# A change to a kernel

A Trainium2 kernel in raw Bass. Each change is traced through the code before it is run; then its result is given, and at the end why.

## The inputs

From the reference program:

~~~python
kernel_name = 'mk_early_fusion_d1_tok_img1024_r4_fcc297'
~~~

The reference program's inputs, by name, type and shape:

~~~text
x: float32 [32, 96, 96, 3]
txt: float32 [32, 77, 256]
L0_tok_W: float32 [256, 768]
L0_tok_b: float32 [256]
L0_attn_Wq: float32 [256, 256]
L0_attn_Wk: float32 [256, 256]
L0_attn_Wv: float32 [256, 256]
L0_attn_Wo: float32 [256, 256]
L0_ffn_phi_w: float32 [2048, 256]
L0_ffn_phi_b: float32 [2048]
L0_ffn_expert_w: float32 [64, 256, 256]
L0_ffn_expert_b: float32 [64, 256]
~~~

## The kernel

This version passes the check below. Parts that the changes do not touch are left out, as marked.

~~~python
import numpy as np
import concourse.bass as bass
from concourse import mybir
from contextlib import ExitStack
F32 = mybir.dt.float32
F32R = mybir.dt.float32r
ALU = mybir.AluOpType
ACT = mybir.ActivationFunctionType
AX_X = mybir.AxisListType.X
BATCH, PATCHES, WORDS, C = 32, 36, 77, 256
T = PATCHES + WORDS
TOKENS = BATCH * T
PDIM = 16 * 16 * 3
KP = PDIM // 128
KC = C // 128
HEADS, DH = 16, 16
EXPERTS, SLOTS = 64, 32
E = EXPERTS * SLOTS
EB = E // 128
# ... lines 20 to 25 left out
FULL_TILES = TOKENS // 128
TAIL = TOKENS - FULL_TILES * 128
TILES = FULL_TILES + 1
TG = 4
# ... lines 30 to 40 left out
def val(n):
    return n if isinstance(n, int) else n.k * n.per + n.rest
def head_of(g, j):
    return 8 * (g // 2) + 2 * j + g % 2
def embed(nc, patches, wt, bias_row, emb, loads):
    tiles = BATCH * PATCHES // 128
    with ExitStack() as ctx:
        sb = lambda name, shape, dt=F32: ctx.enter_context(nc.sbuf_tensor(f"embed_{name}", shape, dt))
        sem = lambda name: ctx.enter_context(nc.semaphore(f"embed_{name}"))
# ... lines 50 to 54 left out
        acc = [ctx.enter_context(nc.psum_tensor(f"embed_acc{i}", [128, C], F32)) for i in range(2)]
# ... lines 56 to 89 left out
        def _(pe):
            pe.wait_ge(w_in, 16)
            for t in range(tiles):
# ... lines 93 to 95 left out
                for k in range(KP):
                    last = nc.tensor.matmul(acc[t % 2][:], px[:, t % 2, k, :], wt_sb[:, k, :],
# ... lines 98 to 107 left out
def attend(nc, emb, txt, rope_cos, rope_sin, ident, wqk, wv, wo, h2):
    (wqk_hi, wqk_lo), (wv_hi, wv_lo), (wo_hi, wo_lo) = wqk, wv, wo
    with ExitStack() as ctx:
        sb = lambda name, shape, dt=F32: ctx.enter_context(nc.sbuf_tensor(f"attend_{name}", shape, dt))
        pb = lambda name, shape: ctx.enter_context(nc.psum_tensor(f"attend_{name}", shape, F32))
        sem = lambda name: ctx.enter_context(nc.semaphore(f"attend_{name}"))
# ... lines 114 to 120 left out
        xn = [sb(f"xn{i}", [T, C]) for i in range(2)]
        xt_hi = [sb(f"xt_hi{i}", [128, KC, T], F32R) for i in range(2)]
        xt_lo = [sb(f"xt_lo{i}", [128, KC, T], F32R) for i in range(2)]
# ... lines 124 to 138 left out
        p_turn = [pb(f"p_turn{i}", [128, 4, T]) for i in range(2)]
# ... lines 140 to 149 left out
        stats_ok, mv_ok, xn_ok = sem("stats_ok"), sem("mv_ok"), sem("xn_ok")
        var_ok, rstd_ok = sem("var_ok"), sem("rstd_ok")
        xt_ps_ok, xt_hi_ok, xt_lo_ok = sem("xt_ps_ok"), sem("xt_hi_ok"), sem("xt_lo_ok")
# ... lines 153 to 172 left out
        def _(sp):
            sp.dma_start(cos[:], rope_cos).then_inc(tables_in, 16)
            sp.dma_start(sin[:], rope_sin).then_inc(tables_in, 16)
            def load(dst, ld, b, par):
                sp.dma_start(dst[par][0:PATCHES, :], emb[bass.ds(val(b * PATCHES), PATCHES), :]).then_inc(ld[par], 16)
                sp.dma_start(dst[par][PATCHES:T, :], txt[bass.ds(val(b * WORDS), WORDS), :]).then_inc(ld[par], 16)
            for b in range(2):
                load(h_in, h_ld, b, b)
            def step(b, half, par, projects, turns, scores, finishes):
                if projects:
                    sp.wait_ge(xn_ok, val(b + 3))
                    if not isinstance(b, int) or b + 4 < BATCH:
                        load(h_in, h_ld, b + 4, par)
                if scores:
                    if not isinstance(b, int) or b >= 2:
                        sp.wait_ge(h2_ok, val(b - 1))
                    load(h_res, hr_ld, b, par)
                if finishes:
                    sp.wait_ge(h2_ok, val(b))
                    sp.dma_start(h2[bass.ds(val((b - 1) * T), T), :], h_out[1 - par][:]).then_inc(h2_out[1 - par], 16)
# ... lines 193 to 202 left out
        def _(dve):
# ... lines 204 to 225 left out
            def step(b, half, par, projects, turns, scores, finishes):
# ... lines 227 to 249 left out
                if projects:
# ... lines 251 to 256 left out
                    for e in range(2):
                        last = nc.vector.tensor_tensor(
# ... lines 259 to 286 left out
        def _(pool):
            pool.wait_ge(consts, 3)
            def step(b, half, par, projects, turns, scores, finishes):
                if projects:
                    pool.wait_ge(mv_ok, val(b + 3))
                    nc.gpsimd.tensor_tensor(mv[:, 1:2], mv[:, 1:2], eps[:], ALU.add).then_inc(var_ok, 1)
                    pool.wait_ge(var_ok, val(b + 3))
                    if not isinstance(b, int) or b >= -1:
                        pool.wait_ge(xn_ok, val(b + 2))
                    nc.gpsimd.tensor_tensor(rstd[:], mv[:, 1:2], power[:], ALU.pow).then_inc(rstd_ok, 1)
                    pool.wait_ge(rope_ok, val(b + 3))
                    if not isinstance(b, int) or b >= -1:
                        pool.wait_ge(hi_ok, val(2 * (b + 2)))
                    nc.gpsimd.tensor_tensor(turned[:], rope_a[:], rope_b[:], ALU.add).then_inc(turned_ok, 1)
                    for s, slot in ((0, 2), (1, 1)):
                        pool.wait_ge(hi_ok, val(2 * (b + 2) + s + 1))
                        nc.gpsimd.tensor_tensor(stack[par][:, s, :, slot * DH:(slot + 1) * DH].bitcast(F32R),
                                                turned[:, s * HEADS:(s + 1) * HEADS, :],
                                                stack[par][:, s, :, 0:DH], ALU.subtract).then_inc(lo_ok, 1)
# ... lines 306 to 308 left out
        def _(act):
            act.wait_ge(consts, 3)
            def exp_group(b, g):
                act.wait_ge(sub_ok, val(GROUPS * b + g + 1))
                nc.scalar.activation(prob[g % 2][:], prob[g % 2][:], ACT.Exp, scale=DH ** -0.5).then_inc(exp_ok, 1)
            def keep_prob_t(b, g):
# ... lines 315 to 317 left out
                nc.scalar.activation(prob_t[g % 2][:], p_turn[g % 2][0:T], ACT.Copy).then_inc(pt_ok, 1)
            def keep_qkt(b, par, n):
# ... lines 320 to 323 left out
                nc.scalar.activation(dst[:, 4 * (n % 2):4 * (n % 2) + 4, 0:T], p_turn[n % 2][:], ACT.Copy).then_inc(qkt_ok, 1)
            def step(b, half, par, projects, turns, scores, finishes):
# ... lines 326 to 328 left out
                if projects:
                    act.wait_ge(xt_ps_ok, val(b + 3))
                    if not isinstance(b, int) or b >= 0:
                        act.wait_ge(v_ps_ok, val(b + 1))
                    nc.scalar.activation(xt_hi[par][:], xt_ps, ACT.Copy).then_inc(xt_hi_ok, 1)
# ... lines 334 to 345 left out
                if turns:
# ... lines 347 to 351 left out
                    nc.scalar.activation(vp[1 - par][:, :, 0:DH], p_v[:, 0, :].rearrange("p (h d) -> p h d", d=DH),
                                         ACT.Copy).then_inc(v_ok, 1)
                if projects:
# ... lines 355 to 357 left out
                    for s, step_ in ((0, 1), (1, 2)):
                        dst = stack[par][:, s].rearrange("p h (r d) -> p h r d", d=DH)[:, :, 0:step_ + 1:step_, :]
                        src = turned[:, s * HEADS:(s + 1) * HEADS, :].unsqueeze(2).broadcast_to([T, HEADS, 2, DH])
                        nc.scalar.activation(dst.bitcast(F32R), src, ACT.Copy).then_inc(hi_ok, 1)
                if finishes:
# ... lines 363 to 365 left out
                    nc.scalar.activation(ont_hi[:], xt_ps, ACT.Copy).then_inc(ont_hi_ok, 1)
                if scores:
# ... lines 368 to 370 left out
                    nc.scalar.activation(ot_sb[:], p_ot[:], ACT.Copy).then_inc(ot_ok, 1)
            steps(act, step)
        @block.tensor
        def _(pe):
            pe.wait_ge(consts, 3)
            def score(b, par, g):
# ... lines 377 to 379 left out
                for j in range(GH):
                    h = head_of(g, j)
                    last = nc.tensor.matmul(p_score[g % 2][:, j, :], qt[par][base:base + 3 * DH, h // 2, 0:T],
                                            kt[par][base:base + 3 * DH, h // 2, :], start=True, stop=True)
                last.then_inc(score_ok, 1)
            def turn_probs(b, g):
                pe.wait_ge(exp_ok, val(GROUPS * b + g + 1))
                for j in range(GH):
                    last = nc.tensor.transpose(p_turn[g % 2][0:T, j, :], prob[g % 2][:, j, :], ident[0:T, 0:T])
                last.then_inc(pt_ps_ok, 1)
            def weigh_values(b, par, g):
                pe.wait_ge(pt_ok, val(GROUPS * b + g + 1))
                for j in range(GH):
                    last = nc.tensor.matmul(p_ot[32 * j:32 * j + 32, g, :], vp[par][:, head_of(g, j), :],
                                            prob_t[g % 2][:, j, :], start=True, stop=True)
                last.then_inc(pv_ok, 1)
            def turn_qk(b, par, n):
                for i in range(4):
                    hp = 4 * (n % 2) + i
                    last = nc.tensor.transpose(p_turn[n % 2][:, i, :],
                                               stack[1 - par][:, n // 2, 2 * hp:2 * hp + 2, :], ident[0:T, 0:T])
                last.then_inc(qkt_ps_ok, 1)
            def split_product(out, hi, lo, w_hi, w_lo):
                n = 0
                for a, w in ((hi, w_hi), (hi, w_lo), (lo, w_hi)):
                    for k in range(KC):
                        last = nc.tensor.matmul(out, a[:, k, :], w[:, k, :], start=n == 0, stop=n == 3 * KC - 1)
                        n += 1
                return last
            def step(b, half, par, projects, turns, scores, finishes):
# ... lines 410 to 414 left out
                if projects:
                    pe.wait_ge(xn_ok, val(b + 3))
                    if not first or b >= -1:
                        pe.wait_ge(xt_lo_ok, val(b + 2))
                    if not first or b >= 2:
                        pe.wait_ge(ont_lo_ok, val(b - 1))
                    for k in range(KC):
                        last = nc.tensor.transpose(xt_ps[:, k, :], xn[par][:, 128 * k:128 * k + 128], ident[0:T, 0:T])
                    last.then_inc(xt_ps_ok, 1)
# ... lines 424 to 429 left out
                if projects:
                    pe.wait_ge(xt_lo_ok, val(b + 3))
                    if not first or b >= -1:
                        pe.wait_ge(rope_ok, val(b + 2))
                    split_product(p_qk[:], xt_hi[par], xt_lo[par], wqk_hi, wqk_lo).then_inc(qk_ok, 1)
# ... lines 435 to 452 left out
                if turns:
# ... lines 454 to 463 left out
                    split_product(p_v[:, 0, :], xt_hi[1 - par], xt_lo[1 - par], wv_hi, wv_lo).then_inc(v_ps_ok, 1)
                if finishes:
                    pe.wait_ge(ot_ok, val(b))
                    if projects:
                        pe.wait_ge(xt_lo_ok, val(b + 3))
                    for g in range(GROUPS):
                        last = nc.tensor.transpose(p_misc[0:T, 128 * g:128 * g + 128], ot_sb[:, g, :], ident[:, :])
                    last.then_inc(o_ps_ok, 1)
                    pe.wait_ge(on_ok, val(b))
                    for k in range(KC):
                        last = nc.tensor.transpose(xt_ps[:, k, :], on[:].rearrange("p g j d -> p (g j d)")[:, 128 * k:128 * k + 128],
                                                   ident[0:T, 0:T])
                    last.then_inc(ont_ps_ok, 1)
# ... lines 477 to 481 left out
def dispatch(nc, h2, phi, slot_bias, ident, xacc, ct_out):
    phi_hi, phi_lo = phi
    bias_rows, bias_ones = slot_bias
    with ExitStack() as ctx:
        sb = lambda name, shape, dt=F32: ctx.enter_context(nc.sbuf_tensor(f"dispatch_{name}", shape, dt))
        pb = lambda name, shape: ctx.enter_context(nc.psum_tensor(f"dispatch_{name}", shape, F32))
        sem = lambda name: ctx.enter_context(nc.semaphore(f"dispatch_{name}"))
        RING = 2 * TG
        h_t = [sb(f"h_t{i}", [128, C]) for i in range(2)]
        xn = [sb(f"xn{i}", [128, C]) for i in range(2)]
        x = [sb(f"x{i}", [128, C]) for i in range(RING)]
        stats, mv, rstd, power = sb("stats", [128, 6]), sb("mv", [128, 2]), sb("rstd", [128, 1]), sb("power", [128, 1])
        eps = sb("eps", [128, 1])
        xt_hi, xt_lo = sb("xt_hi", [128, KC, 128], F32R), sb("xt_lo", [128, KC, 128], F32R)
        dmax, cmax = sb("dmax", [128, EXPERTS]), sb("cmax", [128, SLOTS])
        dsum, csum = sb("dsum", [128, 2, EXPERTS]), sb("csum", [128, 2, SLOTS])
        disp = [sb(f"disp{i}", [128, EXPERTS, SLOTS]) for i in range(RING)]
        comb = [sb(f"comb{i}", [128, EXPERTS, SLOTS]) for i in range(2)]
        ct = [sb(f"ct{i}", [128, EB, 128]) for i in range(2)]
        logits = pb("logits", [128, EXPERTS, SLOTS])
        p_turn = [pb(f"p_turn{i}", [128, 4, 128]) for i in range(2)]
        p_sum = [pb(f"p_sum{i}", [128, 2, C]) for i in range(2)]
        NB = 4
        XB = EXPERTS // NB
        bank = lambda c: slice(c * XB, (c + 1) * XB)
        consts = sem("consts")
        h_ld, ct_st = [sem("h_ld0"), sem("h_ld1")], [sem("ct_st0"), sem("ct_st1")]
        stats_ok, mv_ok, var_ok, rstd_ok, x_ok = sem("stats_ok"), sem("mv_ok"), sem("var_ok"), sem("rstd_ok"), sem("x_ok")
        xt_ps_ok, xt_hi_ok, xt_lo_ok = sem("xt_ps_ok"), sem("xt_hi_ok"), sem("xt_lo_ok")
        logit_ok, dmax_ok, dsub_ok, cmax_ok, csub_ok = sem("logit_ok"), sem("dmax_ok"), sem("dsub_ok"), sem("cmax_ok"), sem("csub_ok")
        dexp_ok, cexp_ok, dsum_ok, csum_ok = sem("dexp_ok"), sem("cexp_ok"), sem("dsum_ok"), sem("csum_ok")
        drec_ok, crec_ok, disp_ok, comb_ok = sem("drec_ok"), sem("crec_ok"), sem("disp_ok"), sem("comb_ok")
        kept_ok = sem("kept_ok")
        ct_ps_ok, ct_ok, sum_ok, acc_ok = sem("ct_ps_ok"), sem("ct_ok"), sem("sum_ok"), sem("acc_ok")
        block = ctx.enter_context(nc.Block())
        UNITS = EB // 2
# ... lines 518 to 524 stand in the diff
                    step(Count(k, RING, c), lambda n, c=c: Count(k, TG, (c + n) // 2), c, 128)
# ... lines 526 to 531 stand in the diff
            if not static(t):
                return [(2 * t - UNITS + i, PER * (c % TG) + i) for i in range(PER)]
            if t < TG:
                return []
            g = FULL_TILES // TG - 1 + t - FULL_TILES
            return [(UNITS * g + u, u) for u in range(UNITS)]
        @block.sync
        def _(sp):
            def load(t, par, rows=128):
                sp.dma_start(h_t[par][0:rows], h2[bass.ds(val(t * 128), rows), :]).then_inc(h_ld[par], 16)
            load(0, 0)
            load(1, 1)
            def store(t, par, rows):
                for q in range(4):
                    sp.wait_ge(ct_ok, val(4 * t + q + 1))
# ... lines 547 to 559 stand in the diff
            for t in range(-1, TG):
                step(t, None, t, 128)
            with sp.Fori(0, (FULL_TILES - 2 * TG) // TG) as k:
                for c in range(TG, 2 * TG):
                    step(Count(k, TG, c), None, c, 128)
            for t in range(FULL_TILES - TG, FULL_TILES + 2):
                step(t, None, t, 128)
            sp.wait_ge(ct_st[0], 64 * ((TILES + 1) // 2))
            sp.wait_ge(ct_st[1], 64 * (TILES // 2))
        @block.vector
        def _(dve):
            for i in range(2):
                nc.vector.memset(xacc[:, i * EB // 2:(i + 1) * EB // 2, :], 0.0).then_inc(acc_ok, 1)
            nc.vector.memset(eps[:], EPS)
            nc.vector.memset(power[:], -0.5).then_inc(consts, 1)
            dve.wait_ge(acc_ok, 2)
            def norm(n, par, xc, rows, half):
                dve.wait_ge(h_ld[par], val(16 * (half + 1)))
                nc.vector.bn_stats(stats[0:rows], h_t[par][0:rows]).then_inc(stats_ok, 1)
                dve.drain()
                nc.vector.bn_aggr(mv[0:rows], stats[0:rows]).then_inc(mv_ok, 1)
            def norm_end(n, par, xc, rows):
                dve.wait_ge(rstd_ok, val(n + 1))
                if not static(n) or n >= 2:
                    dve.wait_ge(kept_ok, val(n - 1))
                    dve.wait_ge(xt_ps_ok, val(n - 1))
                nc.vector.tensor_scalar(xn[xc % 2][0:rows], h_t[par][0:rows], mv[0:rows, 0:1], rstd[0:rows],
                                        ALU.subtract, ALU.mult).then_inc(x_ok, 1)
            def keep_sum(s, u):
                dve.wait_ge(sum_ok, val(s + 1))
# ... lines 590 to 608 stand in the diff
                        dve.wait_ge(ct_ps_ok, val(4 * (t - 1)))
                    for b in range(NB):
# ... lines 611 to 652 stand in the diff
                    d = disp[c % RING][0:rows]
                    nc.gpsimd.tensor_tensor(d, d, dsum[0:rows, 1].unsqueeze(2).broadcast_to([rows, EXPERTS, SLOTS]),
                                            ALU.mult).then_inc(disp_ok, 1)
                    pool.wait_ge(crec_ok, val(t + 1))
                    m = comb[c % 2][0:rows]
                    nc.gpsimd.tensor_tensor(m, m, csum[0:rows, 1].unsqueeze(1).broadcast_to([rows, EXPERTS, SLOTS]),
                                            ALU.mult).then_inc(comb_ok, 1)
            steps(pool, step)
# ... lines 661 to 753 stand in the diff
                        for n_th, d in enumerate(tiles):
                            last = nc.tensor.matmul(p_sum[u % 2][:, i, :],
# ... lines 756 to 761 stand in the diff
        sb = lambda name, shape, dt=F32: ctx.enter_context(nc.sbuf_tensor(f"experts_{name}", shape, dt))
        pb = lambda name, shape: ctx.enter_context(nc.psum_tensor(f"experts_{name}", shape, F32))
        sem = lambda name: ctx.enter_context(nc.semaphore(f"experts_{name}"))
        RING = 8
        w = [sb(f"w{i}", [128, EPB, KC, C]) for i in range(RING)]
        eb = sb("eb", [128, EB, C])
        stats, mv, rstd = sb("stats", [128, EB, 6]), sb("mv", [128, EB, 2]), sb("rstd", [128, EB])
        power = sb("power", [128, EB])
        xs = sb("xs", [128, EB, C])
        xst = [sb(f"xst{i}", [128, KC, 128]) for i in range(2)]
        y = sb("y", [128, 2, C])
        p_t = [pb(f"p_t{i}", [128, KC, 128]) for i in range(2)]
        p_y = [pb(f"p_y{i}", [128, C]) for i in range(2)]
        eb_in, w_in = sem("eb_in"), [sem(f"w_in{i}") for i in range(RING)]
        clip_ok, stats_ok, mv_ok, var_ok, rstd_ok = sem("clip_ok"), sem("stats_ok"), sem("mv_ok"), sem("var_ok"), sem("rstd_ok")
        consts, norm_ok, tanh_ok, t_ps_ok, t_ok = sem("consts"), sem("norm_ok"), sem("tanh_ok"), sem("t_ps_ok"), sem("t_ok")
        y_ps_ok, y_ok, hi_ok, lo_ok = sem("y_ps_ok"), sem("y_ok"), sem("hi_ok"), sem("lo_ok")
        block = ctx.enter_context(nc.Block())
        @block.sync
        def _(sp):
            for j in range(EPB):
                sp.dma_start(eb[SLOTS * j:SLOTS * (j + 1)], ebias[j:j + 1].broadcast_to([SLOTS, EB, C])).then_inc(eb_in, 16)
            for i in range(EB):
                if i >= RING:
                    sp.wait_ge(y_ps_ok, i - RING + 1)
                sp.dma_start(w[i % RING][:], wexp[i]).then_inc(w_in[i % RING], 16)
        @block.vector
        def _(dve):
            nc.vector.memset(power[:], -0.5).then_inc(consts, 1)
            nc.vector.tensor_scalar(xacc[:], xacc[:], CLIP_LO, CLIP_HI, ALU.max, ALU.min).then_inc(clip_ok, 1)
            dve.wait_ge(clip_ok, 1)
            for i in range(EB):
                nc.vector.bn_stats(stats[:, i], xacc[:, i]).then_inc(stats_ok, 1)
            dve.wait_ge(stats_ok, EB)
            for i in range(EB):
                nc.vector.bn_aggr(mv[:, i], stats[:, i]).then_inc(mv_ok, 1)
            dve.wait_ge(rstd_ok, 1)
            for i in range(EB):
                nc.vector.tensor_scalar(xs[:, i], xacc[:, i], mv[:, i, 0:1], rstd[:, i:i + 1], ALU.subtract,
# ... lines 801 to 808 left out
        def _(pool):
            pool.wait_ge(consts, 1)
            pool.wait_ge(mv_ok, EB)
            nc.gpsimd.tensor_scalar(mv[:, :, 1], mv[:, :, 1], EPS, None, ALU.add).then_inc(var_ok, 1)
            pool.wait_ge(var_ok, 1)
            nc.gpsimd.tensor_tensor(rstd[:], mv[:, :, 1], power[:], ALU.pow).then_inc(rstd_ok, 1)
            for i in range(EB):
                pool.wait_ge(hi_ok, i + 1)
                nc.gpsimd.tensor_tensor(y_lo[:, i], y[:, i % 2], y_hi[:, i].bitcast(F32), ALU.subtract).then_inc(lo_ok, 1)
            pool.wait_ge(lo_ok, EB)
        @block.scalar
        def _(act):
# ... lines 821 to 823 left out
            for i in range(EB + 1):
                if i < EB:
# ... lines 826 to 828 left out
                    nc.scalar.activation(xst[i % 2][:], p_t[i % 2][:], ACT.Copy).then_inc(t_ok, 1)
                if i >= 1:
                    act.wait_ge(y_ok, i)
                    nc.scalar.activation(y_hi[:, i - 1], y[:, (i - 1) % 2], ACT.Copy).then_inc(hi_ok, 1)
        @block.tensor
        def _(pe):
            for i in range(EB + 1):
                if i < EB:
# ... lines 837 to 839 left out
                    for k in range(KC):
                        last = nc.tensor.transpose(p_t[i % 2][:, k], xs[:, i, 128 * k:128 * k + 128], ident[:, :])
                    last.then_inc(t_ps_ok, 1)
                if i >= 1:
                    n = i - 1
                    pe.wait_ge(t_ok, val(n + 1))
                    pe.wait_ge(w_in[n % RING], val(16 * (n // RING + 1)))
                    if n >= 2:
                        pe.wait_ge(y_ok, val(n - 1))
                    for k in range(KC):
                        for j in range(EPB):
                            last = nc.tensor.matmul(p_y[n % 2][SLOTS * j:SLOTS * (j + 1), :],
                                                    xst[n % 2][:, k, SLOTS * j:SLOTS * (j + 1)],
                                                    w[n % RING][:, j, k, :], start=k == 0, stop=k == KC - 1)
                    last.then_inc(y_ps_ok, 1)
def combine(nc, ct_in, h2, y_hi, y_lo, out):
    with ExitStack() as ctx:
        sb = lambda name, shape, dt=F32: ctx.enter_context(nc.sbuf_tensor(f"combine_{name}", shape, dt))
        sem = lambda name: ctx.enter_context(nc.semaphore(f"combine_{name}"))
        RING = 4
        raw = [sb(f"raw{i}", [128, EB, 128]) for i in range(RING)]
        h_t = [sb(f"h_t{i}", [128, C]) for i in range(RING)]
# ... lines 862 to 864 left out
        p_o = [ctx.enter_context(nc.psum_tensor(f"combine_p_o{i}", [128, C], F32)) for i in range(2)]
        ld, h_ld, st = [sem(f"ld{i}") for i in range(RING)], [sem(f"h_ld{i}") for i in range(RING)], [sem("st0"), sem("st1")]
        hi_ok, lo_ok, mm_ok, o_ok = sem("hi_ok"), sem("lo_ok"), sem("mm_ok"), sem("o_ok")
        block = ctx.enter_context(nc.Block())
        static = lambda t: isinstance(t, int)
        def steps(eng, step):
            for t in range(RING):
                step(t, 0, t, 128)
            with eng.Fori(0, FULL_TILES // RING - 1) as k:
                for c in range(RING):
                    step(Count(k, RING, RING + c), Count(k, 1, 1), c, 128)
            step(FULL_TILES, FULL_TILES // RING, 0, TAIL)
        @block.sync
        def _(sp):
            def step(t, turn, c, rows):
                if not static(t) or t >= RING:
                    sp.wait_ge(lo_ok, val(t - RING + 1))
                sp.dma_start(raw[c][:, :, 0:rows], ct_in[bass.ds(val(t * 128), 128), :, 0:rows]).then_inc(ld[c], 16)
                if not static(t) or t >= RING:
                    sp.wait_ge(o_ok, val(t - RING + 1))
                sp.dma_start(h_t[c][0:rows], h2[bass.ds(val(t * 128), rows), :]).then_inc(h_ld[c], 16)
            steps(sp, step)
        @block.scalar
        def _(act):
            def step(t, turn, c, rows):
                act.wait_ge(ld[c], val(16 * (turn + 1)))
                if not static(t) or t >= 2:
                    act.wait_ge(mm_ok, val(t - 1))
                nc.scalar.activation(hi[c % 2][:, :, 0:rows], raw[c][:, :, 0:rows], ACT.Copy).then_inc(hi_ok, 1)
            steps(act, step)
        @block.vector
        def _(dve):
# ... lines 897 to 902 left out
            def step(t, turn, c, rows):
                dve.wait_ge(hi_ok, val(t + 1))
                if not static(t) or t >= 2:
                    dve.wait_ge(mm_ok, val(t - 1))
                nc.vector.tensor_tensor(lo[c % 2][:, :, 0:rows], raw[c][:, :, 0:rows], hi[c % 2][:, :, 0:rows].bitcast(F32),
                                        ALU.subtract).then_inc(lo_ok, 1)
                if not static(t) or t >= 1:
                    finish(t - 1, turn if c else turn - 1, (c - 1) % RING, 128)
            steps(dve, step)
            finish(FULL_TILES, FULL_TILES // RING, 0, TAIL)
        @block.gpsimd
        def _(pool):
            def step(t, turn, c, rows):
                pool.wait_ge(o_ok, val(t + 1))
                pool.dma_start(out[bass.ds(val(t * 128), rows), :], o[c % 2][0:rows]).then_inc(st[c % 2], 16)
            steps(pool, step)
            pool.wait_ge(st[0], 16 * ((TILES + 1) // 2))
            pool.wait_ge(st[1], 16 * (TILES // 2))
        @block.tensor
        def _(pe):
            def step(t, turn, c, rows):
                pe.wait_ge(lo_ok, val(t + 1))
                if not static(t) or t >= 2:
                    pe.wait_ge(o_ok, val(t - 1))
                n = 0
                for a, y in ((hi, y_hi), (hi, y_lo), (lo, y_hi)):
                    for e in range(EB):
                        last = nc.tensor.matmul(p_o[c % 2][0:rows], a[c % 2][:, e, 0:rows], y[:, e, :],
                                                start=n == 0, stop=n == 3 * EB - 1)
                        n += 1
                last.then_inc(mm_ok, 1)
            steps(pe, step)
def program(nc, patches, txt, wt, tok_b, wqk, wv, wo, phi, phi_b, wexp, ebias, rope_cos, rope_sin, identity, out):
    emb = nc.dram_tensor("emb", (BATCH * PATCHES, C), F32, kind="Internal").ap()
    h2 = nc.dram_tensor("h2", (TOKENS, C), F32, kind="Internal").ap()
    ct = nc.dram_tensor("combine_t", (TILES * 128, EB, 128), F32, kind="Internal").ap()
    def parts(ctx, name, shape):
        return [ctx.enter_context(nc.sbuf_tensor(f"{name}_{part}", shape, F32R)) for part in ("hi", "lo")]
    with nc.sbuf_tensor("ident", [128, 128], F32) as ident, nc.sbuf_tensor("xacc", [128, EB, C], F32) as xacc:
        with ExitStack() as slots:
            phi_parts = parts(slots, "phi", [128, KC, E])
            bias_rows = slots.enter_context(nc.sbuf_tensor("bias_rows", [64, E], F32R))
            bias_ones = slots.enter_context(nc.sbuf_tensor("bias_ones", [64, 128], F32R))
            load_constants(nc, identity, ident, phi_b, bias_rows, bias_ones)
            with ExitStack() as projections:
                wqk_parts = parts(projections, "wqk", [128, KC, 2 * C])
                wv_parts = parts(projections, "wv", [128, KC, C])
                wo_parts = parts(projections, "wo", [128, KC, C])
                embed(nc, patches, wt, tok_b, emb, [(wqk, *wqk_parts), (wv, *wv_parts), (wo, *wo_parts),
                                                    (phi, *phi_parts)])
                attend(nc, emb, txt, rope_cos, rope_sin, ident, wqk_parts, wv_parts, wo_parts, h2)
            dispatch(nc, h2, phi_parts, (bias_rows, bias_ones), ident, xacc, ct)
        with ExitStack() as outputs:
            y_parts = parts(outputs, "y", [128, EB, C])
            experts(nc, xacc, wexp, ebias, ident, *y_parts)
            combine(nc, ct, h2, *y_parts, out)
def load_constants(nc, identity, ident, phi_b, bias_rows, bias_ones):
    with (nc.sbuf_tensor("bias_raw", [64, E], F32) as raw, nc.semaphore("in_ok") as in_ok,
          nc.semaphore("hi_ok") as hi_ok, nc.semaphore("zero_ok") as zero_ok, nc.semaphore("lo_ok") as lo_ok,
          nc.sbuf_tensor("bias_hi", [64, E], F32R) as hi, nc.Block() as block):
        @block.sync
        def _(sp):
            sp.dma_start(ident[:], identity).then_inc(in_ok, 16)
            sp.dma_start(raw[:], phi_b.broadcast_to([64, E])).then_inc(in_ok, 16)
        @block.vector
        def _(dve):
            nc.vector.memset(bias_rows[:].bitcast(F32), 0.0)
            nc.vector.memset(bias_ones[:].bitcast(F32), 1.0).then_inc(zero_ok, 1)
# ... lines 971 to 1009 left out
~~~

## The check

Each version is built for the chip and then run in the instruction-level simulator with its race detector on. The run must end, and the outputs must be finite and agree with the reference within bounds. A version can fail by a data race, a semaphore race, a deadlock, NaN or inf, wrong values, a read of memory that it has not written, or a refusal by the build. The simulator fills memory that was never written with NaN and refuses most reads of bytes that still belong to an earlier tile.

## Change 1, to the kernel above

~~~diff
--- before.py
+++ after.py
@@ -518,7 +518,7 @@
         PER = UNITS // TG
         def steps(eng, step):
             straight = lambda t: step(t, lambda n: (t + n) // 2, t, TAIL if t == FULL_TILES else 128)
-            for t in range(-1, TG):
+            for t in range(-2, TG):
                 straight(t)
             with eng.Fori(0, (FULL_TILES - TG) // RING) as k:
                 for c in range(TG, TG + RING):
@@ -526,6 +526,10 @@
             straight(FULL_TILES)
             straight(FULL_TILES + 1)
         static = lambda t: isinstance(t, int)
+        def flags(t):
+            if not static(t):
+                return True, True, True, 128
+            return 0 <= t < TILES, 0 <= t + 1 < TILES, t + 2 < TILES, TAIL if t + 1 == FULL_TILES else 128
         def products_of(n, xc):
             return PER * (n - xc % TG) - UNITS
         def sums(t, c):
@@ -547,13 +551,12 @@
                     sp.dma_start(ct_out[bass.ds(val(t * 128), 128), 4 * q:4 * q + 4, 0:rows],
                                  ct[par][:, 4 * q:4 * q + 4, 0:rows]).then_inc(ct_st[par], 16)
             def step(t, half, c, rows):
-                if not static(t) or t + 3 < TILES:
-                    if static(t) and t < 0:
-                        sp.wait_ge(x_ok, 1)
-                        load(2, 0)
+                if not static(t) or t + 3 <= TILES:
+                    sp.wait_ge(x_ok, val(t + 2))
+                    if not static(t) or t + 3 < TILES:
+                        load(t + 3, (c + 3) % 2, TAIL if static(t) and t + 3 == FULL_TILES else 128)
                     else:
-                        sp.wait_ge(x_ok, val(t + 2))
-                        load(t + 3, (c + 3) % 2, TAIL if static(t) and t + 3 == FULL_TILES else 128)
+                        load(0, TILES % 2)
                 if not static(t) or t >= 1:
                     store(t - 1, (c + 1) % 2,
                           TAIL if static(t) and t - 1 == FULL_TILES else 128)
@@ -590,19 +593,26 @@
                 nc.vector.tensor_tensor(xacc[:, 2 * u:2 * u + 2, :], p_sum[u % 2][:], xacc[:, 2 * u:2 * u + 2, :],
                                         ALU.add).then_inc(acc_ok, 1)
             def step(t, half, c, rows):
-                live = not static(t) or 0 <= t < TILES
-                more = not static(t) or t + 1 < TILES
-                nrows = TAIL if static(t) and t + 1 == FULL_TILES else 128
+                live, nxt, ahead, nrows = flags(t)
+                def dispatch_in(b):
+                    dve.wait_ge(logit_ok, val(NB * t + b + 1))
+                    nc.vector.reduce_max(dmax[0:rows, bank(b)], logits[0:rows, bank(b), :], AX_X).then_inc(dmax_ok, 1)
+                    dve.wait_ge(dmax_ok, val(NB * t + b + 1))
+                    if b == 0 and (not static(t) or t >= RING):
+                        dve.wait_ge(acc_ok, val(products_of(t, c) + 2))
+                    nc.vector.tensor_tensor(disp[c % RING][0:rows, bank(b), :], logits[0:rows, bank(b), :],
+                                            dmax[0:rows, bank(b)].unsqueeze(2).broadcast_to([rows, XB, SLOTS]),
+                                            ALU.subtract).then_inc(dsub_ok, 1)
                 if live:
-                    for b in range(NB):
-                        dve.wait_ge(logit_ok, val(NB * t + b + 1))
-                        nc.vector.reduce_max(dmax[0:rows, bank(b)], logits[0:rows, bank(b), :], AX_X).then_inc(dmax_ok, 1)
-                        dve.wait_ge(dmax_ok, val(NB * t + b + 1))
-                        if b == 0 and (not static(t) or t >= RING):
-                            dve.wait_ge(acc_ok, val(products_of(t, c) + 2))
-                        nc.vector.tensor_tensor(disp[c % RING][0:rows, bank(b), :], logits[0:rows, bank(b), :],
-                                                dmax[0:rows, bank(b)].unsqueeze(2).broadcast_to([rows, XB, SLOTS]),
-                                                ALU.subtract).then_inc(dsub_ok, 1)
+                    dispatch_in(0)
+                    dispatch_in(1)
+                if nxt:
+                    dve.wait_ge(xt_hi_ok, val(t + 2))
+                    nc.vector.tensor_tensor(xt_lo[:, :, 0:nrows], p_turn[0][:, 0:KC, 0:nrows],
+                                            xt_hi[:, :, 0:nrows].bitcast(F32), ALU.subtract).then_inc(xt_lo_ok, 1)
+                if live:
+                    dispatch_in(2)
+                    dispatch_in(3)
                     nc.vector.reduce_max(cmax[0:rows], logits[0:rows].rearrange("p n s -> p s n"), AX_X).then_inc(cmax_ok, 1)
                     dve.wait_ge(cmax_ok, val(t + 1))
                     if not static(t) or t >= 2:
@@ -611,42 +621,40 @@
                         nc.vector.tensor_tensor(comb[c % 2][0:rows, bank(b), :], logits[0:rows, bank(b), :],
                                                 cmax[0:rows].unsqueeze(1).broadcast_to([rows, XB, SLOTS]),
                                                 ALU.subtract).then_inc(csub_ok, 1)
-                if more:
-                    norm(t + 1, (c + 1) % 2, c + 1, nrows, half(1))
+                if ahead:
+                    norm(t + 2, c % 2, c + 2, 128 if not static(t) or t + 2 < FULL_TILES else TAIL, half(2))
                 if live:
                     dve.wait_ge(dexp_ok, val(2 * (t + 1)))
                     if not static(t) or t >= 1:
                         dve.wait_ge(disp_ok, val(t))
                     nc.vector.reduce_sum(dsum[0:rows, 0], disp[c % RING][0:rows], AX_X).then_inc(dsum_ok, 1)
-                if more:
-                    norm_end(t + 1, (c + 1) % 2, c + 1, nrows)
+                if ahead:
+                    norm_end(t + 2, c % 2, c + 2, 128)
                 if live:
                     dve.wait_ge(dsum_ok, val(t + 1))
                     nc.vector.reciprocal(dsum[0:rows, 1], dsum[0:rows, 0]).then_inc(drec_ok, 1)
+                for s, u in sums(t, c)[:PER]:
+                    keep_sum(s, u)
+                if live:
                     dve.wait_ge(cexp_ok, val(2 * (t + 1)))
                     if not static(t) or t >= 1:
                         dve.wait_ge(comb_ok, val(t))
                     nc.vector.reduce_sum(csum[0:rows, 0], comb[c % 2][0:rows].rearrange("p n s -> p s n"), AX_X).then_inc(csum_ok, 1)
                     dve.wait_ge(csum_ok, val(t + 1))
                     nc.vector.reciprocal(csum[0:rows, 1], csum[0:rows, 0]).then_inc(crec_ok, 1)
-                if more:
-                    dve.wait_ge(xt_hi_ok, val(t + 2))
-                    nc.vector.tensor_tensor(xt_lo[:, :, 0:nrows], p_turn[0][:, 0:KC, 0:nrows],
-                                            xt_hi[:, :, 0:nrows].bitcast(F32), ALU.subtract).then_inc(xt_lo_ok, 1)
-                for s, u in sums(t, c):
+                for s, u in sums(t, c)[PER:]:
                     keep_sum(s, u)
             steps(dve, step)
         @block.gpsimd
         def _(pool):
             pool.wait_ge(consts, 1)
             def step(t, half, c, rows):
-                live = not static(t) or 0 <= t < TILES
-                more = not static(t) or t + 1 < TILES
-                nrows = TAIL if static(t) and t + 1 == FULL_TILES else 128
-                if more:
-                    pool.wait_ge(mv_ok, val(t + 2))
+                live, nxt, ahead, nrows = flags(t)
+                if ahead:
+                    nrows = TAIL if static(t) and t + 2 == FULL_TILES else 128
+                    pool.wait_ge(mv_ok, val(t + 3))
                     nc.gpsimd.tensor_tensor(mv[0:nrows, 1:2], mv[0:nrows, 1:2], eps[0:nrows], ALU.add).then_inc(var_ok, 1)
-                    pool.wait_ge(var_ok, val(t + 2))
+                    pool.wait_ge(var_ok, val(t + 3))
                     nc.gpsimd.tensor_tensor(rstd[0:nrows], mv[0:nrows, 1:2], power[0:nrows], ALU.pow).then_inc(rstd_ok, 1)
                 if live:
                     pool.wait_ge(drec_ok, val(t + 1))
@@ -661,93 +669,74 @@
         @block.scalar
         def _(act):
             def step(t, half, c, rows):
-                live = not static(t) or 0 <= t < TILES
-                more = not static(t) or t + 1 < TILES
-                nrows = TAIL if static(t) and t + 1 == FULL_TILES else 128
-                two = lambda i: slice(2 * i * XB, 2 * (i + 1) * XB)
-                if live:
-                    for i in range(2):
-                        act.wait_ge(dsub_ok, val(NB * t + 2 * i + 2))
-                        d = disp[c % RING][0:rows, two(i), :]
-                        nc.scalar.activation(d, d, ACT.Exp).then_inc(dexp_ok, 1)
-                    for i in range(2):
-                        act.wait_ge(csub_ok, val(NB * t + 2 * i + 2))
-                        m = comb[c % 2][0:rows, two(i), :]
-                        nc.scalar.activation(m, m, ACT.Exp).then_inc(cexp_ok, 1)
-                if not static(t) or t >= 1:
-                    prow = TAIL if static(t) and t - 1 == FULL_TILES else 128
-                    for q in range(4):
-                        act.wait_ge(ct_ps_ok, val(4 * (t - 1) + q + 1))
-                        if q == 0 and (not static(t) or t >= 3):
-                            act.wait_ge(ct_st[(c + 1) % 2], val(64 * half(-1)))
-                        nc.scalar.activation(ct[(c + 1) % 2][:, 4 * q:4 * q + 4, 0:prow], p_turn[q % 2][:, :, 0:prow],
-                                             ACT.Copy).then_inc(ct_ok, 1)
-                if more:
-                    act.wait_ge(xt_ps_ok, val(t + 2))
-                    if not static(t) or t >= 0:
-                        act.wait_ge(logit_ok, val(NB * (t + 1)))
-                    nc.scalar.activation(xt_hi[:, :, 0:nrows], p_turn[0][:, 0:KC, 0:nrows], ACT.Copy).then_inc(xt_hi_ok, 1)
+                live, nxt, ahead, nrows = flags(t)
+                prow = TAIL if static(t) and t - 1 == FULL_TILES else 128
+                def exp_half(buf, before, done, i):
+                    act.wait_ge(before, val(NB * t + 2 * i + 2))
+                    part = buf[0:rows, 2 * i * XB:2 * (i + 1) * XB, :]
+                    nc.scalar.activation(part, part, ACT.Exp).then_inc(done, 1)
+                def keep_quarter(q):
+                    act.wait_ge(ct_ps_ok, val(4 * (t - 1) + q + 1))
+                    if q == 0 and (not static(t) or t >= 3):
+                        act.wait_ge(ct_st[(c + 1) % 2], val(64 * half(-1)))
+                    nc.scalar.activation(ct[(c + 1) % 2][:, 4 * q:4 * q + 4, 0:prow], p_turn[q % 2][:, :, 0:prow],
+                                         ACT.Copy).then_inc(ct_ok, 1)
                 if live:
                     act.wait_ge(x_ok, val(t + 1))
                     if not static(t) or t >= RING:
                         act.wait_ge(acc_ok, val(products_of(t, c) + 2))
                     nc.scalar.activation(x[c % RING][0:rows], xn[c % 2][0:rows], ACT.Copy).then_inc(kept_ok, 1)
+                if nxt:
+                    act.wait_ge(xt_ps_ok, val(t + 2))
+                    nc.scalar.activation(xt_hi[:, :, 0:nrows], p_turn[0][:, 0:KC, 0:nrows], ACT.Copy).then_inc(xt_hi_ok, 1)
+                if live:
+                    exp_half(disp[c % RING], dsub_ok, dexp_ok, 0)
+                if not static(t) or t >= 1:
+                    keep_quarter(0)
+                    keep_quarter(1)
+                if live:
+                    exp_half(disp[c % RING], dsub_ok, dexp_ok, 1)
+                    exp_half(comb[c % 2], csub_ok, cexp_ok, 0)
+                if not static(t) or t >= 1:
+                    keep_quarter(2)
+                    keep_quarter(3)
+                if live:
+                    exp_half(comb[c % 2], csub_ok, cexp_ok, 1)
             steps(act, step)
         @block.tensor
         def _(pe):
-            def step(t, half, c, rows):
-                live = not static(t) or 0 <= t < TILES
-                more = not static(t) or t + 1 < TILES
-                nrows = TAIL if static(t) and t + 1 == FULL_TILES else 128
-                if live:
-                    pe.wait_ge(xt_lo_ok, val(t + 1))
-                    for b in range(NB):
-                        if not static(t) or t >= 1:
-                            pe.wait_ge(csub_ok, val(NB * (t - 1) + b + 1))
-                        out = logits[0:rows, bank(b), :]
-                        cols = slice(512 * b, 512 * (b + 1))
-                        nc.tensor.matmul(out, bias_ones[:, 0:rows], bias_rows[:, cols], start=True, stop=False)
-                        for i, (a, w) in enumerate(((xt_hi, phi_hi), (xt_hi, phi_lo), (xt_lo, phi_hi))):
-                            for k in range(KC):
-                                last = nc.tensor.matmul(out, a[:, k, 0:rows], w[:, k, cols], start=False,
-                                                        stop=i == 2 and k == KC - 1)
-                        last.then_inc(logit_ok, 1)
-                if not static(t) or t >= 1:
-                    prow = TAIL if static(t) and t - 1 == FULL_TILES else 128
+            def turn_x(t, c, nrows):
+                pe.wait_ge(x_ok, val(t + 2))
+                if not static(t) or t >= 2:
+                    pe.wait_ge(ct_ok, val(4 * (t - 2) + 3))
+                for k in range(KC):
+                    last = nc.tensor.transpose(p_turn[0][:, k, 0:nrows], xn[(c + 1) % 2][0:nrows, 128 * k:128 * k + 128],
+                                               ident[0:nrows, 0:nrows])
+                last.then_inc(xt_ps_ok, 1)
+            def turn_weights(t, c, q):
+                prow = TAIL if static(t) and t - 1 == FULL_TILES else 128
+                flat = comb[(c + 1) % 2][0:prow].rearrange("p n s -> p (n s)")
+                if q == 0:
                     pe.wait_ge(comb_ok, val(t))
-                    flat = comb[(c + 1) % 2][0:prow].rearrange("p n s -> p (n s)")
-                    for q in range(4):
-                        if q >= 2:
-                            pe.wait_ge(ct_ok, val(4 * (t - 1) + q - 1))
-                        elif q == 0 and (not static(t) or t < TILES):
-                            pe.wait_ge(xt_lo_ok, val(t + 1))
-                        elif q == 0:
-                            pe.wait_ge(ct_ok, val(4 * (t - 1)))
-                        if q == 1 and (not static(t) or t >= 2):
-                            pe.wait_ge(ct_ok, val(4 * (t - 1)))
-                        for i in range(4):
-                            e = 4 * q + i
-                            last = nc.tensor.transpose(p_turn[q % 2][:, i, 0:prow], flat[:, 128 * e:128 * e + 128],
-                                                       ident[0:prow, 0:prow])
-                        last.then_inc(ct_ps_ok, 1)
-                if more:
-                    pe.wait_ge(x_ok, val(t + 2))
-                    if not static(t) or t >= 1:
-                        pe.wait_ge(ct_ok, val(4 * (t - 1) + 3))
-                    for k in range(KC):
-                        last = nc.tensor.transpose(p_turn[0][:, k, 0:nrows], xn[(c + 1) % 2][0:nrows, 128 * k:128 * k + 128],
-                                                   ident[0:nrows, 0:nrows])
-                    last.then_inc(xt_ps_ok, 1)
+                    if not static(t) or t + 1 < TILES:
+                        pe.wait_ge(xt_lo_ok, val(t + 2))
+                if (q > 0 or static(t) and t + 1 >= TILES) and (not static(t) or 4 * (t - 1) + q - 1 > 0):
+                    pe.wait_ge(ct_ok, val(4 * (t - 1) + q - 1))
+                for i in range(4):
+                    e = 4 * q + i
+                    last = nc.tensor.transpose(p_turn[q % 2][:, i, 0:prow], flat[:, 128 * e:128 * e + 128],
+                                               ident[0:prow, 0:prow])
+                last.then_inc(ct_ps_ok, 1)
+            def multiply_group(t, c, units):
                 tail = static(t) and t == FULL_TILES + 1
-                for m, (s, u) in enumerate(sums(t, c)):
-                    if tail:
-                        tiles, n = [FULL_TILES % RING], TAIL
-                    else:
-                        g = (c // TG + 1) % 2
-                        tiles, n = range(TG * g, TG * g + TG), 128
-                    if m == 0:
-                        pe.wait_ge(disp_ok, val(FULL_TILES + 1 if tail else t - c % TG))
-                        pe.wait_ge(kept_ok, val(FULL_TILES + 1 if tail else t - c % TG))
+                if tail:
+                    tiles, n = [FULL_TILES % RING], TAIL
+                else:
+                    g = (c // TG + 1) % 2
+                    tiles, n = range(TG * g, TG * g + TG), 128
+                for s, u in units:
+                    pe.wait_ge(disp_ok, val(FULL_TILES + 1 if tail else t - c % TG))
+                    pe.wait_ge(kept_ok, val(FULL_TILES + 1 if tail else t - c % TG))
                     pe.wait_ge(acc_ok, val(s + 1))
                     for i in range(2):
                         e = 2 * u + i
@@ -756,6 +745,34 @@
                                                     disp[d][0:n].rearrange("p n s -> p (n s)")[:, 128 * e:128 * e + 128],
                                                     x[d][0:n], start=n_th == 0, stop=n_th == len(tiles) - 1)
                     last.then_inc(sum_ok, 1)
+            def multiply_logits(t, nrows):
+                pe.wait_ge(xt_lo_ok, val(t + 2))
+                for b in range(NB):
+                    if not static(t) or t >= 0:
+                        pe.wait_ge(csub_ok, val(NB * t + b + 1))
+                    out = logits[0:nrows, bank(b), :]
+                    cols = slice(512 * b, 512 * (b + 1))
+                    nc.tensor.matmul(out, bias_ones[:, 0:nrows], bias_rows[:, cols], start=True, stop=False)
+                    for i, (a, w) in enumerate(((xt_hi, phi_hi), (xt_hi, phi_lo), (xt_lo, phi_hi))):
+                        for k in range(KC):
+                            last = nc.tensor.matmul(out, a[:, k, 0:nrows], w[:, k, cols], start=False,
+                                                    stop=i == 2 and k == KC - 1)
+                    last.then_inc(logit_ok, 1)
+            def step(t, half, c, rows):
+                live, nxt, ahead, nrows = flags(t)
+                units = sums(t, c)
+                if nxt:
+                    turn_x(t, c, nrows)
+                multiply_group(t, c, units[:1])
+                if not static(t) or t >= 1:
+                    turn_weights(t, c, 0)
+                    turn_weights(t, c, 1)
+                multiply_group(t, c, units[1:])
+                if not static(t) or t >= 1:
+                    turn_weights(t, c, 2)
+                    turn_weights(t, c, 3)
+                if nxt:
+                    multiply_logits(t, nrows)
             steps(pe, step)
 def experts(nc, xacc, wexp, ebias, ident, y_hi, y_lo):
     with ExitStack() as ctx:
~~~

### Trace

1. Diff in order, constants first: TOKENS = 32*113 = 3616, so FULL_TILES = 28, TAIL = 32, TILES = 29; EB = 16, UNITS = 8, PER = 2, TG = 4, RING = 8.
   - `steps` starts at -2. The Fori runs (28-4)//8 = 3 trips, t = 4..27, then straight 28 and 29.
   - `flags` gives live, nxt, ahead, nrows; symbolic steps give all True and 128.
   - SP: one load form, plus `load(0, TILES % 2)` at t = 26 (h_t, h_ld).
   - DVE: `dispatch_in` split around the xt_lo write; norm moved two tiles ahead; `sums` split at PER around csum.
   - Pool: mv and rstd counts follow the two-ahead norm.
   - ACT: x copy first, xt_hi next without its logit_ok wait; disp and comb exps interleaved with the p_turn quarters (ct).
   - PE: turn_x first, one sum unit, quarters 0 and 1, the remaining units, quarters 2 and 3, logits for t+1 last.

2. Is the odd load stray? SP at t = 26 waits x_ok >= 28 (norm_end of tile 27 done, so h_t[1] is free) and issues `load(0, 1)`. The shared loop reaches symbolic t = 27, where `ahead` is True, so DVE runs `norm(29, 1, ...)` and waits h_ld[1] >= 16*(14+1) = 240. Odd tiles 1..27 give 14 loads, and the extra one makes 15. So this load feeds a padding tile and is waited for.

3. First trips. At t = -2 only `ahead` holds: DVE waits h_ld[0] >= 16, Pool waits mv_ok >= 1 then var_ok >= 1, and norm_end(0) waits rstd_ok >= 1 and makes x_ok 1. At t = -1, turn_x waits x_ok >= 1, ACT waits xt_ps_ok >= 1, DVE waits xt_hi_ok >= 1, and multiply_logits waits xt_lo_ok >= 1. `sums` is empty for t < 4. The start runs.

4. Tile 28 is normalized with 128 rows in symbolic t = 26, but only 32 rows are loaded. Are rows 32..127 unwritten? h_t[0] still holds tile 26 there, so the values are finite. At t = 28, `rows` is TAIL and only logits[0:32] is used. No unwritten read here.

5. The removed `act.wait_ge(logit_ok, ...)` before the xt_hi overwrite: does PE still read xt_hi? ACT waits xt_ps_ok >= t+2, posted by turn_x(t), which follows multiply_logits(t-1) on PE. The Trainium skill's TensorE page states that matmuls start and complete in program order, and it makes a PE transpose a matmul. The transpose's increment therefore covers the earlier logit matmuls, and xt_lo follows through xt_hi_ok.

6. p_turn reuse. turn_x(t) waits ct_ok >= 4*(t-2)+3, meaning quarter 2 of tile t-2, the last ACT reader of p_turn[0]. Quarter 0 waits xt_lo_ok >= t+2, covering DVE's read. Quarters 1, 2 and 3 wait 4*(t-1)+0, +1 and +2, each the previous reader of that buffer. At t = 28, quarter 0 waits 107 = 4*26+3. The buffers stay ordered.

7. Buffer lifetimes for the earlier norm: norm_end(n) overwrites xn[n % 2], last used by tile n-2, after `kept_ok >= n-1` and `xt_ps_ok >= n-1`. Those counts include tile n-2's copy and transpose. At t = 8, disp slot 0 is rewritten after acc_ok >= products_of + 2 = 8 + 2 = 10, so all eight units of group 0 are summed.

8. A middle trip, t = 9, for cycles. units are s = 10 and 11. PE unit 10 needs acc_ok >= 11, i.e. 9 sums after the two memset increments; unit 11 needs 12, i.e. 10 sums. Sums 0..9 were kept at t = 4..8, so neither unit needs a sum from this step. Quarters 2 and 3 can follow, ACT can finish the second comb exp, and DVE passes `cexp_ok >= 2*(t+1)`. No cycle arises with two units a step.

9. The last group breaks that assumption. At static t = 28, `g = FULL_TILES // TG - 1 + t - FULL_TILES` = 6, and `[(UNITS * g + u, u) for u in range(UNITS)]` returns eight units, s = 48..55. PE does unit 48, then quarters 0 and 1, then `multiply_group(t, c, units[1:])`, all seven of 49..55, and only after them `turn_weights(t, c, 2)`.

10. Can all seven run? Each waits `acc_ok >= s + 1`. acc_ok is 2 from the memsets plus one per keep_sum. Before t = 28 the sums 0..47 are kept, so it stands at 50.
    - Unit 48 needs 49 and unit 49 needs 50; both pass.
    - Unit 50 needs 51, i.e. keep_sum(48); unit 51 needs 52, i.e. keep_sum(49). Both are in `sums(t, c)[:PER]`, before csum on DVE, so they pass.
    - Unit 52 needs 53, i.e. keep_sum(50), which is in `sums(t, c)[PER:]`, placed after csum.

11. What does DVE need to reach keep_sum(50)? Step 28 is live, so `dve.wait_ge(cexp_ok, val(2 * (t + 1)))` waits for 58. Tiles 0..27 give 56, so both comb exps of tile 28 are required. ACT's order at t = 28 is disp 0, quarters 0 and 1, disp 1, comb 0, `keep_quarter(2)`, `keep_quarter(3)`, and last `exp_half(comb[c % 2], csub_ok, cexp_ok, 1)`. cexp_ok stops at 57 until quarter 2 is kept.

12. keep_quarter(2) waits ct_ps_ok >= 4*27+3 = 111. That increment comes from PE's turn_weights(28, c, 2), which stands behind unit 52. The ring closes: PE at acc_ok 53 (value 52), DVE at cexp_ok 58 (value 57), ACT at ct_ps_ok 111 (value 110). No other instruction increments these semaphores: keep_sum alone raises acc_ok after the memsets, exp_half alone raises cexp_ok, turn_weights alone raises ct_ps_ok. Before the change, ACT issued both comb exps ahead of the quarters, so the dependency did not exist.

13. Could earlier waits prevent arrival there? Tile 28's logits are issued at t = 27 and its csub completes at t = 28 without PE's help, so the three engines do reach those waits. The unseen line near the comb subtraction does not alter the three printed orders.

14. Forecast: the prefetch, padding tile and buffer reuse close. The three-engine wait ring at t = 28 follows from the queue orders on every schedule, so the run should stop there with a deadlock before output is produced.

Verdict before the run: it deadlocks (chance of passing: 3 in 100).

### Result

The version deadlocked.

~~~text
DeadlockException: Deadlock detected!
simulate(): machine quiescent with 41 timeline(s) still parked — deadlock:
  core 0 I-2675: parked on SemWait { wait: SyncWait { sync_type: semaphore, id: 187, ant_name: Some("dispatch_ct_ok"), wait_mode: sem_ge_imm, wait_value: Some(111), wait_reg: None }, receive_overhead_ns: 0 }
  core 0 I-3448: parked on SemWait { wait: SyncWait { sync_type: semaphore, id: 178, ant_name: Some("dispatch_cexp_ok"), wait_mode: sem_ge_imm, wait_value: Some(58), wait_reg: None }, receive_overhead_ns: 11 }
  core 0 I-3619: parked on SemWait { wait: SyncWait { sync_type: semaphore, id: 182, ant_name: Some("dispatch_crec_ok"), wait_mode: sem_ge_imm, wait_value: Some(29), wait_reg: None }, receive_overhead_ns: 35 }
  core 0 I-4003: parked on SemWait { wait: SyncWait { sync_type: semaphore, id: 186, ant_name: Some("dispatch_ct_ps_ok"), wait_mode: sem_ge_imm, wait_value: Some(111), wait_reg: None }, receive_overhead_ns: 8 }
  core 0 I-5098: parked on SemWait { wait: SyncWait { sync_type: semaphore, id: 189, ant_name: Some("dispatch_acc_ok"), wait_mode: sem_ge_imm, wait_value: Some(53), wait_reg: None }, receive_overhead_ns: 29 }
[cut]
~~~

## Trying a fix

Steps 9 to 12 found this fault: PE is parked at `dispatch_acc_ok` 53, DVE at `dispatch_cexp_ok` 58, ACT at `dispatch_ct_ps_ok` 111. The repair must put quarters 2 and 3 ahead of the units beyond `PER`, matching the split of `sums` on DVE.

~~~diff
--- before.py
+++ after.py
@@ -768,8 +768,9 @@
                     turn_weights(t, c, 0)
                     turn_weights(t, c, 1)
-                multiply_group(t, c, units[1:])
+                multiply_group(t, c, units[1:PER])
                 if not static(t) or t >= 1:
                     turn_weights(t, c, 2)
                     turn_weights(t, c, 3)
+                multiply_group(t, c, units[PER:])
                 if nxt:
                     multiply_logits(t, nrows)
~~~

At t = 28 unit 49 needs only acc_ok 50, so quarters 2 and 3 follow and ACT can raise cexp_ok to 58. Units 50 and 51 need sums 48 and 49, kept before csum; the later sums follow csum. Steps with two units keep their order, and t = 29 has no csum. The remaining risk is a race that the deadlock hid, perhaps around the removed logit_ok wait or the padding tile; the printed waits cover both. Chance of passing: 88 in 100.

The patched version passed the check.

The run confirms the cure: the ring at t = 28 is gone and no second fault shows; the patched version was not run on a chip. Units 50..55 and, at t = 29, 58..63 lose their place ahead of quarters 2 and 3. The forecast's "needs only acc_ok 50" omits disp_ok and kept_ok at 28, both met by then. Keeping all sums ahead of csum on DVE would also break the ring, so "must" in the try is too strong: its order is one repair of several.

## Why change 1 failed

Each engine's queue issues in order, so a wait also holds back every increment behind it on that queue. Before the change PE turned all four quarters of a step ahead of that step's units, so no quarter stood behind a unit of its own step. A chip would stop in the same ring: the Trainium skill's hang page names an unsatisfiable set of semaphore waits as a cause of hangs (chip not run).

The trace in hindsight. Steps 9 to 12 decided it.

Step 13 is false in "the unseen line near the comb subtraction": that line is printed, `dve.wait_ge(ct_ps_ok, val(4 * (t - 1)))`. At t = 28 it asks for 108, the four quarters of tiles 0..26, which PE turns by t = 27, so the conclusion that DVE arrives still holds.

The failing run reached the late step, so the start and the Fori trips do not hang. The patched version keeps the padding load and the buffer waits of steps 2 to 7, and the check accepted them. No second fault was named.

To carry over. When work on several in-order queues is split and interleaved, trace the special last step with its own unit count (here eight instead of two) and follow each wait to the instruction that stands ahead of its increment on the other queues.
